# A change to a kernel

A Trainium2 kernel in raw Bass. Each change is traced through the code before it is run; then its result is given, and at the end why.

## The inputs

From the reference program:

~~~python
kernel_name = 'mk_decoder_preln_d4_seqx_r8_a0a6e4'
~~~

The reference program's inputs, by name, type and shape:

~~~text
x: float32 [16, 128, 128]
ctx_1024: float32 [16, 128, 128]
fside_SxS2_0: float32 [128, 128]
L0_attn_W_attn: float32 [128, 384]
L0_attn_W_proj: float32 [128, 128]
L0_xattn_ifgate_w: float32 [16, 384]
L0_xattn_ifgate_b: float32 [16]
L0_xattn_outnorm_w: float32 [128]
L0_ffn_w_gate: float32 [128, 8]
L0_ffn_w_noise: float32 [128, 8]
L0_ffn_Wd: float32 [8, 128, 64]
L0_ffn_bd: float32 [8, 64]
L0_ffn_Wu: float32 [8, 64, 128]
L0_ffn_bu: float32 [8, 128]
L1_attn_rotation_params: float32 [16, 8]
L1_attn_entangle_params: float32 [16, 8]
L1_xattn_ln_g: float32 [128]
L1_xattn_ln_b: float32 [128]
L1_xattn_cln_g: float32 [128]
L1_xattn_cln_b: float32 [128]
L1_xattn_Wq: float32 [128, 1024]
L1_xattn_Wkv: float32 [128, 128]
L1_xattn_Wo: float32 [1024, 128]
L1_xattn_Wff1: float32 [128, 1024]
L1_xattn_Wff2: float32 [512, 128]
L1_ffn_W1: float32 [512, 128]
L1_ffn_b1: float32 [512]
L1_ffn_W2: float32 [128, 512]
L1_ffn_b2: float32 [128]
L1_ffn_scale: float32 []
L2_attn_W_in: float32 [128, 512]
L2_attn_conv_w: float32 [256, 1, 4]
L2_attn_conv_b: float32 [256]
L2_attn_W_x: float32 [256, 96]
L2_attn_W_dt: float32 [64, 256]
L2_attn_b_dt: float32 [256]
L2_attn_A_log: float32 [256, 16]
L2_attn_D_param: float32 [256]
L2_attn_W_out: float32 [256, 128]
L2_xattn_W_q: float32 [128, 1024]
L2_xattn_W_k: float32 [128, 1024]
L2_xattn_W_v: float32 [128, 1024]
L2_xattn_W_out: float32 [1024, 128]
L2_xattn_b_out: float32 [128]
L2_ffn_w_gate: float32 [352, 128]
L2_ffn_w_up: float32 [352, 128]
L2_ffn_w_down: float32 [128, 352]
L3_attn_Wq: float32 [128, 512]
L3_attn_bq: float32 [512]
L3_attn_Wk: float32 [128, 512]
L3_attn_bk: float32 [512]
L3_attn_Wv: float32 [128, 512]
L3_attn_bv: float32 [512]
L3_attn_Wo: float32 [512, 128]
L3_attn_bo: float32 [128]
L3_attn_alpha: float32 [8, 64]
L3_attn_aug_param: float32 [1, 8, 64]
L3_attn_ln_scale: float32 [128]
L3_attn_ln_bias: float32 [128]
L3_xattn_w: float32 [1, 1, 128]
L3_xattn_u: float32 [1, 1, 128]
L3_ffn_gate_w: float32 [14, 128]
L3_ffn_w1: float32 [14, 128, 256]
L3_ffn_b1: float32 [14, 256]
L3_ffn_w2: float32 [14, 256, 128]
L3_ffn_b2: float32 [14, 128]
~~~

## The kernel

This version passes the check below. Parts that the changes do not touch are left out, as marked.

~~~python
from contextlib import ExitStack
import numpy as np
import concourse.bass as bass
from concourse import mybir
from concourse.alu_op_type import AluOpType as ALU
F32 = mybir.dt.float32
BF16 = mybir.dt.bfloat16
I32 = mybir.dt.int32
ACT = mybir.ActivationFunctionType
AX = mybir.AxisListType
P = 128
NB = 16
D = 128
QUAD = 4
NQ = NB // QUAD
TOK = NB * P
QT = QUAD * P
# ... lines 18 to 26 stand in the diff
                     wv=(128, 64), wo=(128, 1024), wff1=(128, 1024), wff2=(128, 512)),
    "l1_ffn": dict(w1=(128, 512), b1=(128, 4), w2=(128, 512), b2=(1, 128), scale=(128, 1)),
    "l2_mamba": dict(w_in=(128, 512), conv_w=(128, 8), conv_b=(128, 2), w_x=(128, 256), w_dt=(128, 256),
# ... lines 30 to 41 left out
    for name, (rows, cols) in LAYOUT[group].items():
# ... lines 43 to 45 left out
def whole(x):
    return isinstance(x, int)
def after(eng, sem, value):
    if whole(value) and value <= 0:
        return
    eng.wait_ge(sem, value)
def heads4(ap):
    return ap.rearrange("p (h k) -> p h k", h=4)
def along(ap, shape):
    return ap.unsqueeze(len(ap.shape)).broadcast_to(shape)
def bodies(eng, body):
    body(0, 0)
    with eng.Fori(0, NB // 2 - 1) as i:
        body(i, 1)
        body(i, 2)
    body(0, NB - 1)
    body(0, NB)
class Scope:
    def __init__(self, nc, G, tag):
        self.nc, self.G, self.tag, self.stack, self.sems = nc, G, tag, ExitStack(), []
# ... lines 66 to 71 left out
    def sb(self, name, shape, dt=F32):
        return self.stack.enter_context(self.nc.sbuf_tensor(f"{self.tag}_{name}", shape, dt))
    def sem(self, name):
        handle = self.nc.alloc_semaphore(f"{self.tag}_{name}")
        self.sems.append(handle)
        return handle
# ... lines 78 to 87 left out
class Link:
    def __init__(self, eng, sem, base=0):
        self.eng, self.sem, self.base, self.n = eng, sem, base, 0
    def __call__(self, ins):
        self.n += 1
        ins.then_inc(self.sem, 1)
        self.eng.wait_ge(self.sem, self.base + self.n)
    def note(self, ins):
        self.n += 1
        ins.then_inc(self.sem, 1)
    def catch(self):
        self.eng.wait_ge(self.sem, self.base + self.n)
def row_stats(nc, s, src, eps):
# ... lines 101 to 106 left out
    neg_half = s.sb("neg_half", [P, NB])
    own, ready, rstd, exponent = s.sem("stats_own"), s.sem("var_ready"), s.sem("rstd"), s.sem("exponent")
    def stats_of(dve, half):
        bs = slice(HALF * half, HALF * (half + 1))
        link = Link(dve, own, (HALF + 6) * half)
# ... lines 112 to 120 left out
        nc.vector.tensor_scalar(ve[:, bs], apart2, 1.0 / D, eps, ALU.mult, ALU.add).then_inc(ready, 1)
        link(nc.vector.tensor_scalar(mean[:, bs], both, 0.5, None, ALU.mult))
    def rstd_of(pool, half):
        bs = slice(HALF * half, HALF * (half + 1))
        if half == 0:
            nc.gpsimd.memset(neg_half[:], -0.5).then_inc(exponent, 1)
        pool.wait_ge(exponent, 1)
        pool.wait_ge(ready, half + 1)
        nc.gpsimd.tensor_tensor(rs[:, bs], ve[:, bs], neg_half[:, bs], ALU.pow).then_inc(rstd, 1)
    return mean, rs, rstd, stats_of, rstd_of
def layernorm(nc, G, tag, weights, src=None, outT=None, eps=1e-5, gT=None, bT=None, also=None, fetch=None):
    src = src or (lambda b: G.x[:, b, :])
    outT = G.xnT if outT is None else outT
    spent, G.spent = G.spent, []
    for handle in G.cleared:
        nc.release_semaphore(handle)
    G.cleared = []
    with Scope(nc, G, f"ln_{tag}") as s:
        mean, rs, rstd, stats_of, rstd_of = row_stats(nc, s, src, eps)
        normed, turned, stored = (s.sem(n) for n in ("normed", "turned", "stored"))
        block = s.block()
        @block.sync
        def _(sp):
            if fetch:
                for group in EARLY:
                    sp.wait_ge(G.loaded[group], 16)
                sp.dma_start(G.pack[fetch], G.aps[fetch]).then_inc(G.loaded[fetch], 16)
            clear_spent(nc, G, sp, spent)
            if weights:
                sp.wait_ge(G.loaded[weights], 16)
        @block.vector
        def _(dve):
            stats_of(dve, 0)
            stats_of(dve, 1)
            for b in range(NB):
                if b % (NB // 2) == 0:
                    dve.wait_ge(rstd, 1 + b // (NB // 2))
                view, dst = src(b), G.xn[:, b, :]
                if len(view.shape) == 3:
                    dst = dst.rearrange("p (h d) -> p h d", h=view.shape[1])
                nc.vector.tensor_scalar(dst, view, mean[:, b:b + 1], rs[:, b:b + 1], ALU.subtract, ALU.mult)\
                  .then_inc(normed, 1)
            if also:
                dve.wait_ge(G.loaded[weights], 16)
                also(dve)
        @block.gpsimd
        def _(pool):
            for half in range(2):
                rstd_of(pool, half)
        @block.tensor
        def _(pe):
            for q in range(NQ):
                pe.wait_ge(normed, QUAD * (q + 1))
                for j in range(QUAD):
                    mm = nc.tensor.transpose(G.ps[:, q, j * P:(j + 1) * P], G.xn[:, q * QUAD + j, :], G.c["ident"])
                mm.then_inc(turned, 1)
        @block.scalar
        def _(act):
            for q in range(NQ):
                act.wait_ge(turned, q + 1)
                dst, bank = outT[:, q * QUAD:(q + 1) * QUAD, :], heads4(G.ps[:, q, :])
                if gT is None:
                    nc.scalar.copy(dst, bank).then_inc(stored, 1)
                else:
                    nc.scalar.activation(dst, bank, ACT.Identity, bias=bT, scale=gT).then_inc(stored, 1)
# ... lines 186 to 191 left out
        self.scale, self.q_scale, self.b_out = scale, q_scale, b_out
        self.mask, self.bias, self.on_keys = mask, bias, on_keys
def attention(nc, G, cfg):
# ... lines 195 to 200 left out
    with Scope(nc, G, cfg.tag) as s:
        q_sb = s.sb("q", [P, 2, cfg.q_cols])
        k_sb = s.sb("k", [P, 2, cfg.k_cols])
        v_sb = s.sb("v", [P, 2, cfg.v_cols]) if cfg.v_cols else None
        src = s.sb("src", [P, 2, P])
        k_one = s.sb("k_one", [P, 2, 512]) if narrow else None
# ... lines 207 to 210 left out
        row_sum = s.sb("row_sum", [P, 2, 16])
# ... lines 212 to 222 left out
        bank = lambda *ns: [G.ps[:, n, :] for n in ns]
        if narrow:
            S, T, PB, EB = bank(0, 1), bank(2, 3), bank(5, 6), bank(7)
        elif cfg.bias:
            S, T, PB, EB = bank(0), bank(2), bank(3, 6), bank(1, 7)
        else:
            S, T, PB, EB = bank(0, 1), bank(2), bank(3, 6), bank(7)
# ... lines 230 to 244 left out
        block = s.block()
# ... lines 246 to 474 left out
            def stage(b, slot):
                if cfg.q_scale is None:
                    nc.gpsimd.tensor_copy(src[:, slot, :], cfg.kvT[:, b, :]).then_inc(src_ready, 1)
                else:
                    nc.gpsimd.tensor_copy(k_sb[:, slot, :], cfg.kvT[:, b, :]).then_inc(k_copied, 1)
                    pool.wait_ge(k_copied, b + 1)
                    nc.gpsimd.tensor_tensor(q_sb[:, slot, :], k_sb[:, slot, :], cfg.q_scale.broadcast_to([P, P]), ALU.mult)\
                      .then_inc(src_ready, 1)
# ... lines 483 to 512 left out
        own = s.sem("own")
# ... lines 514 to 516 left out
        attention(nc, G, Heads(tag="l1_attn", dv=8, narrow=True, v_cols=0, kvT=G.xnT, proj=[], end=[], reader={}, w={},
                               q_scale=q_scale[:]))
# ... lines 519 to 536 left out
        gate = s.sb("gate", [P, 2, QT])
        hidden = s.sb("hidden", [P, CH, QT])
        made, gated, multiplied, out_made, added = (s.sem(n) for n in ("made", "gated", "multiplied", "out_made", "added"))
        block = s.block()
# ... lines 541 to 561 left out
        def _(act):
            with act.Fori(0, NQ) as q:
                for c in range(CH):
                    act.wait_ge(made, CH * q + c + 1)
                    if c < 2:
                        act.wait_ge(multiplied, CH * q)
                    else:
                        act.wait_ge(multiplied, CH * q + c - 1)
                    nc.scalar.activation(gate[:, c % 2, :], G.ps[:, 2 * (c % 2), :], ACT.Silu).then_inc(gated, 1)
        @block.vector
        def _(dve):
            with dve.Fori(0, NQ) as q:
                for c in range(CH):
                    dve.wait_ge(gated, CH * q + c + 1)
                    dve.wait_ge(out_made, q)
                    nc.vector.tensor_tensor(hidden[:, c, :], gate[:, c % 2, :], G.ps[:, 2 * (c % 2) + 1, :],
                                            ALU.mult).then_inc(multiplied, 1)
                dve.wait_ge(out_made, q + 1)
                x = G.x[:, bass.ds(q * QUAD, QUAD), :]
                nc.vector.tensor_tensor(x, x, heads4(G.ps[:, 4, :]), ALU.add).then_inc(added, 1)
# ... lines 582 to 593 left out
        zeroed, shifted, staged, low1, low2, w1_set, w2_set, h_made, gelued, out_made, added = (
            s.sem(n) for n in ("zeroed", "shifted", "staged", "low1", "low2", "w1_set", "w2_set", "h_made", "gelued",
                               "out_made", "added"))
        block = s.block()
        @block.sync
        def _(sp):
            sp.wait_ge(zeroed, 1)
            sp.dma_start(moved[1:K, :, :], G.xn[0:K - 1, :, :]).then_inc(shifted, 16)
# ... lines 602 to 654 left out
                    nc.vector.scalar_tensor_tensor(w1[:, slot, :], G.ps[:, 0, :], w["scale"], w["w1"], ALU.mult,
                                                   ALU.add).then_inc(w1_set, 1)
                    dve.wait_ge(low2, b + 1)
                    after(dve, out_made, b - 1)
                    nc.vector.scalar_tensor_tensor(w2[:, slot, :], G.ps[:, 1, :], w["scale"], w["w2"], ALU.mult,
                                                   ALU.add).then_inc(w2_set, 1)
# ... lines 661 to 665 left out
        def _(act):
            def body(i, k):
                b, slot = 2 * i + k, k % 2
                if whole(b) and b >= NB:
                    return
                act.wait_ge(h_made, b + 1)
                after(act, out_made, b - 1)
                for c in range(4):
                    ins = nc.scalar.activation(hT[:, slot, c * P:(c + 1) * P], G.ps[:, 2 + slot, c * P:(c + 1) * P],
                                               ACT.Gelu, bias=w["b1"][:, c:c + 1])
                ins.then_inc(gelued, 1)
            bodies(act, body)
# ... lines 678 to 680 left out
        bias = s.sb("bias", [P, 16, P])
        own = s.sem("own")
        def prepare(dve):
            for h in range(16):
                nc.vector.tensor_scalar(bias[:, h, :], w["bias"], 2.0 ** -(h + 1), None, ALU.mult).then_inc(own, 1)
# ... lines 686 to 694 left out
    link = Link(dve, own)
# ... lines 696 to 699 left out
    same, rank, more, keep = (work[:, j, :, :] for j in range(4))
# ... lines 701 to 706 left out
    flat = lambda a: a.rearrange("p b e -> p (b e)")
# ... lines 708 to 715 left out
def l0_moe(nc, G):
    w = G.w["l0_moe"]
    E, CH = 8, 4
    layernorm(nc, G, "l0_moe", "l0_moe")
    with Scope(nc, G, "l0_moe") as s:
# ... lines 721 to 724 left out
        gates = s.sb("gates", [P, NB, E])
# ... lines 726 to 733 left out
        block = s.block()
# ... lines 735 to 737 left out
                mm = nc.tensor.matmul(G.ps[:, 0, b * E:(b + 1) * E], G.xnT[:, b, :], w["wg"], start=True, stop=True)
# ... lines 739 to 741 left out
                mm = nc.tensor.transpose(G.ps[0:E, 4 + b // 4, (b % 4) * P:(b % 4 + 1) * P], gates[:, b, :], G.c["ident"])
# ... lines 743 to 754 left out
                        nc.tensor.matmul(G.ps[:, 2 * (c % 2) + 1, :], G.c["sel_e"][:, c * P:(c + 1) * P],
                                         gatesT[:, bass.ds(q * QUAD, QUAD), :], start=True, stop=True).then_inc(made, 1)
# ... lines 757 to 767 left out
        def _(act):
# ... lines 769 to 773 left out
            with act.Fori(0, NQ // 2) as i:
                for k in range(2):
                    q = 2 * i + k
                    for c in range(CH):
# ... lines 778 to 780 left out
                        nc.scalar.activation(hidden[:, c % 2, :], G.ps[:, 2 * (c % 2), :], ACT.Relu,
                                             bias=w["bd"][:, c:c + 1]).then_inc(relued, 1)
        @block.vector
        def _(dve):
# ... lines 785 to 795 left out
            with dve.Fori(0, NQ // 2) as i:
                for k in range(2):
# ... lines 798 to 805 left out
                    nc.vector.tensor_tensor(x, x, heads4(G.ps[:, 4, :]), ALU.add).then_inc(added, 1)
        @block.gpsimd
        def _(pool):
            pool.wait_ge(gatesT_set, 1)
            with pool.Fori(0, NQ // 2) as i:
                for k in range(2):
                    q = 2 * i + k
                    pool.wait_ge(out_made, 2 * i)
                    nc.gpsimd.tensor_copy(gatesT_q[:, k, :].rearrange("p (b t) -> p b t", b=QUAD),
                                          gatesT[:, bass.ds(q * QUAD, QUAD), :]).then_inc(staged, 1)
def l0_mlstm(nc, G):
    w = G.w["l0_mlstm"]
    H, DH, CAP = 8, 16, 15.0
# ... lines 819 to 885 stand in the diff
                if step == 0:
                    after(pe, o_read, b - 1)
# ... lines 888 to 891 left out
                mm.then_inc(summed, 1)
            def body(i, k):
                b, slot = 2 * i + k, k % 2
                now, before = not whole(b) or b < NB, not whole(b) or b > 0
                for step in range(2):
# ... lines 897 to 904 stand in the diff
                                         start=True, stop=False, skip_group_check=True)
# ... lines 906 to 952 stand in the diff
                    return
                for step in range(2):
                    t = 2 * b + step
                    act.wait_ge(e_made, t + 1)
                    after(act, multiplied, t - 1)
                    for g in range(4):
                        h = 4 * step + g
# ... lines 960 to 982 stand in the diff
                for step in range(2):
                    t = 2 * b + step
                    if now:
                        dve.wait_ge(exped, t + 1)
                        dve.wait_ge(s_made, t + 1)
# ... lines 988 to 1022 stand in the diff
    layernorm(nc, G, "l2_mamba", "l2_mamba", fetch="l3_moe")
    with Scope(nc, G, "l2_mamba") as s:
        A = s.sb("A", [P, 2, NS])
# ... lines 1026 to 1047 left out
        block = s.block()
        bank4 = lambda n: heads4(G.ps[:, n, :])
        @block.tensor
        def _(pe):
            with pe.Fori(0, NQ) as q:
                tokens = G.xnT[:, bass.ds(q * QUAD, QUAD), :]
# ... lines 1054 to 1086 left out
                        nc.tensor.matmul(G.ps[:, 4 + half, :], G.c["ident"], hc[:, n % 2, half, :], start=n == 0,
                                         stop=n == NS - 1).then_inc(y_summed, 1)
# ... lines 1089 to 1136 left out
        def _(dve):
# ... lines 1138 to 1142 left out
            with dve.Fori(0, NQ) as q:
                link = Link(dve, own, 1 + PER * q)
                for half in range(2):
# ... lines 1146 to 1150 left out
                    for t in range(1, 4):
                        ins = nc.vector.scalar_tensor_tensor(out, xp[:, half, :, t:t + P], tap(t), out, ALU.mult, ALU.add)
# ... lines 1153 to 1215 left out
    flat = lambda a: a.rearrange("p n k -> p (n k)")
    scaled, size, count = (w[:, 0:n * FP4] for w in work)
    scale, inverse = (m[:, 0:n] for m in small)
    blocks = lambda a: a.rearrange("p (n k) -> p n k", k=FP4)
    link(v.tensor_reduce(scale, src, AX.X, ALU.max, apply_absolute_value=True))
# ... lines 1221 to 1246 left out
        gate = s.sb("gate", [P, 2, I])
        hid = s.sb("hid", [P, QUAD, I])
# ... lines 1249 to 1253 left out
        block = s.block()
        group = G.pack["l2_ffn"]
# ... lines 1256 to 1300 left out
                    mm = nc.tensor.transpose(G.ps[:, 0, j * P:(j + 1) * P], xq[:, j, :], G.c["ident"])
# ... lines 1302 to 1352 left out
    H, DH, CH = 8, 64, 4
    layernorm(nc, G, "l3_attn", "l3_attn")
    with Scope(nc, G, "l3_attn") as s:
        decay = s.sb("decay", [P, CH])
        rest = s.sb("rest", [P, CH])
        rest_bv = s.sb("rest_bv", [P, CH])
        keep = s.sb("keep", [P, CH, QUAD, P])
        q_sb = s.sb("q", [P, CH, QT])
# ... lines 1361 to 1375 left out
        block = s.block()
# ... lines 1377 to 1388 left out
                    mm = nc.tensor.matmul(G.ps[0:H, 4, :], w["heads"][:, c * H:(c + 1) * H], qk[:, c, :], start=c == 0,
                                          stop=c == CH - 1)
# ... lines 1391 to 1398 left out
                    mm = nc.tensor.transpose(G.ps[0:H, 5, j * P:(j + 1) * P], probs[:, j, :], G.c["ident"])
# ... lines 1400 to 1404 left out
                    nc.tensor.matmul(G.ps[:, 7, :], G.c["sel_e"][:, c * P:(c + 1) * P], probsT[:], start=True, stop=True)\
# ... lines 1406 to 1480 left out
        mean, rs, rstd, stats_of, rstd_of = row_stats(nc, s, lambda b: G.xn[:, b, :], 1e-6)
        own = s.sem("own")
        block = s.block()
        @block.gpsimd
        def _(pool):
            for half in range(2):
                rstd_of(pool, half)
# ... lines 1488 to 1502 left out
    W = P + 2
# ... lines 1504 to 1506 left out
        keep = s.sb("keep", [P, QUAD, W])
# ... lines 1508 to 1514 left out
        den = s.sb("den", [P, QUAD, P])
        wkv = s.sb("wkv", [P, 2, QUAD, P])
        (own, zeroed, ew_set, keep_set, r_set, cur_set, kv_set, scanned, wkv_set, turned, added) = (s.sem(n) for n in (
            "own", "zeroed", "ew_set", "keep_set", "r_set", "cur_set", "kv_set", "scanned", "wkv_set", "turned", "added"))
        block = s.block()
# ... lines 1520 to 1524 left out
        def _(act):
            nc.scalar.activation(r[:], G.xnT[:], ACT.Sigmoid).then_inc(r_set, 1)
            nc.scalar.activation(ew[:], w["w"], ACT.Exp).then_inc(ew_set, 1)
            act.wait_ge(zeroed, 1)
            def body(q, slot, i):
                keys = G.ctxT[:, bass.ds(q * QUAD, QUAD), :]
                act.wait_ge(wkv_set, 2 * i)
                nc.scalar.activation(ek[:, slot, :, 1:1 + P], keys, ACT.Exp)
                nc.scalar.activation(cur[:, slot, :, :], keys, ACT.Exp, bias=w["u"]).then_inc(cur_set, 1)
            pairs(act, body)
        @block.gpsimd
        def _(pool):
            nc.gpsimd.memset(ek[:], 0.0)
            nc.gpsimd.memset(ekv[:], 0.0).then_inc(zeroed, 1)
            pool.wait_ge(zeroed, 1)
            def body(q, slot, i):
                values = G.ctxT[:, bass.ds(q * QUAD, QUAD), :]
                pool.wait_ge(cur_set, q + 1)
                nc.gpsimd.tensor_tensor(ekv[:, slot, :, 1:1 + P], ek[:, slot, :, 1:1 + P], values, ALU.mult)
                nc.gpsimd.tensor_tensor(cur_v[:, slot, :, :], cur[:, slot, :, :], values, ALU.mult).then_inc(kv_set, 1)
            pairs(pool, body)
# ... lines 1546 to 1577 left out
        def _(pe):
            def body(q, slot, i):
                pe.wait_ge(wkv_set, q + 1)
                pe.wait_ge(added, 2 * i)
                for j in range(QUAD):
                    mm = nc.tensor.transpose(G.ps[:, slot, j * P:(j + 1) * P], wkv[:, slot, j, :], G.c["ident"])
                mm.then_inc(turned, 1)
            pairs(pe, body)
def l3_moe(nc, G):
    w = G.w["l3_moe"]
    E, CH = 14, 2
    layernorm(nc, G, "l3_moe", "l3_moe")
    with Scope(nc, G, "l3_moe") as s:
# ... lines 1591 to 1594 left out
        gates = s.sb("gates", [P, NB, E])
# ... lines 1596 to 1602 left out
        block = s.block()
# ... lines 1604 to 1606 left out
                mm = nc.tensor.matmul(G.ps[:, 0, b * E:(b + 1) * E], G.xnT[:, b, :], w["gate"], start=True, stop=True)
# ... lines 1608 to 1610 left out
                mm = nc.tensor.transpose(G.ps[0:E, 4 + b // 4, (b % 4) * P:(b % 4 + 1) * P], gates[:, b, :], G.c["ident"])
# ... lines 1612 to 1657 left out
        def _(dve):
# ... lines 1659 to 1679 left out
            with dve.Fori(0, NQ) as q:
                for e in range(E):
                    dve.wait_ge(y_made, E * q + e + 1)
                    dve.wait_ge(summed, QUAD * (E * q + e))
                    for j in range(QUAD):
                        b = q * QUAD + j
                        nc.vector.scalar_tensor_tensor(G.xn[:, b, :], G.ps[:, 4 + e % 2, j * P:(j + 1) * P],
                                                       gates[:, b, e:e + 1], G.xn[:, b, :], ALU.mult, ALU.add)\
                          .then_inc(summed, 1)
                quad = bass.ds(q * QUAD, QUAD)
                dve.wait_ge(summed, QUAD * E * (q + 1))
                nc.vector.tensor_scalar(G.xn[:, quad, :], G.xn[:, quad, :], 100.0, -100.0, ALU.min, ALU.max)\
                  .then_inc(clipped, 1)
                dve.wait_ge(clipped, q + 1)
                nc.vector.tensor_tensor(G.x[:, quad, :], G.x[:, quad, :], G.xn[:, quad, :], ALU.add).then_inc(added, 1)
# ... lines 1695 to 1701 stand in the diff
            sp.dma_start(G.pack[group], aps[group]).then_inc(G.loaded[group], 16)
# ... lines 1703 to 1718 stand in the diff
        block = s.block()
        @block.sync
        def _(sp):
            sp.dma_start(out, G.x[:]).then_inc(stored, 16)
            sp.wait_ge(stored, 16)
SUBLAYERS = [l0_attn, l0_mlstm, l0_moe, l1_attn, l1_xattn, l1_ffn, l2_mamba, l2_xattn, l2_ffn, l3_attn, l3_rwkv, l3_moe]
class State:
    def __init__(self):
        self.pack, self.w, self.loaded, self.spent, self.cleared = {}, {}, {}, [], []
def program(nc, aps, out, sublayers=None):
    stack = ExitStack()
    with stack:
        G = State()
        def sb(name, shape, dt=F32):
            return stack.enter_context(nc.sbuf_tensor(name, shape, dt))
        G.x = sb("x", [P, NB, D])
        G.xn = sb("xn", [P, NB, D])
        G.xnT = sb("xnT", [P, NB, P])
# ... lines 1737 to 1749 stand in the diff
        for group in LAYOUT:
            cols, total = spans(group)
            if group in EARLY:
# ... lines 1753 to 1759 left out
        G.c = G.w["const"]
        G.c["ones_row"] = G.ones[0:1, 0:P]
        G.ps = stack.enter_context(nc.psum_tensor("ps", [P, 8, 512], F32))
# ... lines 1763 to 1768 left out
def constants():
    t = np.arange(P)
    n_values = 256 - 16 + 1
    values = 1.0 - np.power(np.linspace(0.0, 1.0, n_values, dtype=np.float32), np.float32(1.0 / np.e))
    values = np.concatenate([np.ones(15, np.float32), values.astype(np.float32)])
    back = t[:, None] - t[None, :]
# ... lines 1775 to 1789 stand in the diff
def by_feature(v, rows=P):
    return v.reshape(-1, rows).T
# ... lines 1792 to 1795 left out
def laid_out(a):
    wa = a["L0_attn_W_attn"]
# ... lines 1798 to 1805 stand in the diff
    L["l1_attn"] = dict(rot=a["L1_attn_rotation_params"].reshape(D, 1), ent=a["L1_attn_entangle_params"].reshape(D, 1))
    wkv = a["L1_xattn_Wkv"]
# ... lines 1808 to 1822 left out
    heads = np.zeros((P, 4, 8))
# ... lines 1824 to 1834 left out
def packed(group, arrays):
    cols, total = spans(group)
    out = np.zeros((P, total), np.float32)
    for name, (rows, lo, hi) in cols.items():
        out[0:rows, lo:hi] = arrays[name]
    return out
def host_arrays(a):
    a = {k: np.asarray(v) for k, v in a.items()}
    arrays = {g: packed(g, v) for g, v in laid_out(a).items()}
    ctx = a["ctx_1024"]
    arrays["x"] = np.ascontiguousarray(a["x"].transpose(1, 0, 2))
    arrays["ctxT"] = np.ascontiguousarray(ctx.transpose(2, 0, 1))
# ... lines 1847 to 1855 stand in the diff
    from concourse.bass_utils import run_bass_kernel_spmd
    nc = bacc.Bacc("TRN2", target_bir_lowering=False, num_devices=1)
    arrays = host_arrays(inputs)
    aps = {n: nc.dram_tensor(f"in_{n}", a.shape, F32, kind="ExternalInput").ap() for n, a in arrays.items()}
# ... lines 1860 to 1863 left out
~~~

## The check

Each version is built for the chip and then run in the instruction-level simulator with its race detector on. The run must end, and the outputs must be finite and agree with the reference within bounds. A version can fail by a data race, a semaphore race, a deadlock, NaN or inf, wrong values, a read of memory that it has not written, or a refusal by the build. The simulator fills memory that was never written with NaN and refuses most reads of bytes that still belong to an earlier tile.

## Change 1, to the kernel above

~~~diff
--- before.py
+++ after.py
@@ -18,9 +18,9 @@
 NEG = -1.0e30
 LAYOUT = {
     "const": dict(ident=(128, 128), mask_qk=(128, 128), mask_kq=(128, 128), decay=(128, 128),
-                  heads=(128, 16), sel16=(128, 256), keep=(8, TOK), drop=(8, TOK), sel_e=(8, 512), pairs=(128, 8), rows3=(96, 32)),
+                  heads=(128, 16), heads16=(128, 8), sel_e=(8, 512), pairs=(128, 8), rows3=(96, 32)),
     "l0_attn": dict(wq=(128, 128), wk=(128, 128), wv=(128, 128), wo=(128, 128)),
-    "l0_mlstm": dict(wi=(128, 24), wf=(128, 24), bi=(8, 1), bf=(8, 1), gain=(128, 128)),
+    "l0_mlstm": dict(wg=(128, 48), bias=(128, 2), gain=(128, 128)),
     "l0_moe": dict(wg=(128, 8), wd=(128, 512), bd=(128, 4), wu=(128, 512), bu=(8, 128)),
     "l1_attn": dict(rot=(128, 1), ent=(128, 1)),
     "l1_xattn": dict(ln_g=(128, 1), ln_b=(128, 1), cln_g=(128, 1), cln_b=(128, 1), wq=(128, 1024), wkk=(128, 128),
@@ -819,67 +819,51 @@
     W = DH + 1
     layernorm(nc, G, "l0_mlstm", "l0_mlstm")
     with Scope(nc, G, "l0_mlstm") as s:
-        k_sb = s.sb("k", [64, 2, 512])
-        q_sb = s.sb("q", [64, 2, 512])
-        bias15 = s.sb("bias15", [H, 2])
-        gate_i = s.sb("gate_i", [H, TOK])
-        gate_f = s.sb("gate_f", [H, TOK])
-        cs = s.sb("cs", [H, TOK])
-        a_row = s.sb("a_row", [H, TOK])
-        neg_m = s.sb("neg_m", [H, NB, P])
-        floor_row = s.sb("floor_row", [H, TOK])
-        a_col = s.sb("a_col", [P, NB, H])
-        floor_col = s.sb("floor_col", [P, NB, H])
+        bias15 = s.sb("bias15", [P, 2])
+        wkv = s.sb("wkv", [P, 2 * H])
+        gain = s.sb("gain", [P, D])
+        zeros = s.sb("zeros", [P, P])
+        gates = s.sb("gates", [P, 2, NB, H])
+        gate_i, gate_f = s.sb("gate_i", [P, P]), s.sb("gate_f", [P, P])
+        cs = s.sb("cs", [P, P])
+        a_row = s.sb("a_row", [P, P])
+        neg_m = s.sb("neg_m", [P, P])
+        floor_row = s.sb("floor_row", [P, P])
+        cols = s.sb("cols", [P, 3, NB, H])
+        a_col, m_col, floor_col = (cols[:, n, :, :] for n in range(3))
+        k_one, q_one = s.sb("k_one", [P, 2, P]), s.sb("q_one", [P, 2, P])
+        m_one = s.sb("m_one", [P, 2, H])
+        q_head = s.sb("q_head", [P, 2, 512])
         decay = s.sb("decay", [P, 2, 512])
         weights = s.sb("weights", [P, 2, 512])
-        sums = s.sb("sums", [P, NB, H, W])
-        den = s.sb("den", [P, NB, H])
-        ms = s.sb("ms", [P, NB, H])
-        rrms = s.sb("rrms", [P, NB, H])
-        (bias_set, gates_made, gates_read, e_set, logs_set, own, m_set, d_set, floor_set, a_turned, f_turned, a_copied,
-         f_copied, k_loaded0, k_loaded1, q_made, q_set, e_made, s_made, exped, multiplied, summed, o_read, ms_set,
-         rrms_set) = (s.sem(n) for n in (
-             "bias_set", "gates_made", "gates_read", "e_set", "logs_set", "own", "m_set", "d_set", "floor_set",
-             "a_turned", "f_turned", "a_copied", "f_copied", "k_loaded0", "k_loaded1", "q_made", "q_set", "e_made",
-             "s_made", "exped", "multiplied", "summed", "o_read", "ms_set", "rrms_set"))
-        k_loaded = (k_loaded0, k_loaded1)
+        den, ms, rrms = (s.sb(n, [P, H]) for n in ("den", "ms", "rrms"))
+        neg_half = s.sb("neg_half", [P, H])
+        hid, square = s.sb("hid", [P, H, DH]), s.sb("square", [P, H, DH])
+        (wkv_set, gates_made, gates_copied, gates_turned, gates_set, logs_set, own, rows_set, floor_set, cols_turned,
+         cols_set, staged, m_staged, q_ready, e_made, s_made, exped, multiplied, summed, o_read, ms_set, rrms_set,
+         added, exponent) = (s.sem(n) for n in (
+             "wkv_set", "gates_made", "gates_copied", "gates_turned", "gates_set", "logs_set", "own", "rows_set",
+             "floor_set", "cols_turned", "cols_set", "staged", "m_staged", "q_ready", "e_made", "s_made", "exped",
+             "multiplied", "summed", "o_read", "ms_set", "rrms_set", "added", "exponent"))
         block = s.block()
-        @block.sync
-        def _(sp):
-            def body(i, k):
-                b, slot = 2 * i + k, k % 2
-                if whole(b) and b >= NB:
-                    return
-                after(sp, s_made, 2 * (b - 1))
-                sp.dma_start(k_sb[:, slot, :], G.aps["ctx_heads"][b]).then_inc(k_loaded[slot], 16)
-            bodies(sp, body)
         @block.tensor
         def _(pe):
-            with pe.Fori(0, NQ) as q:
-                quad = bass.ds(q * QUAD, QUAD)
-                pe.wait_ge(gates_read, 2 * q)
-                for bank, wg in ((0, w["wi"]), (1, w["wf"])):
-                    for n, tokens in enumerate((G.xnT, G.ctxT, G.ctxT)):
-                        mm = nc.tensor.matmul(G.ps[0:H, bank, :], wg[:, n * H:(n + 1) * H], tokens[:, quad, :],
-                                              start=n == 0, stop=n == 2)
-                mm.then_inc(gates_made, 1)
-            pe.wait_ge(own, 2)
+            pe.wait_ge(wkv_set, 1)
             for b in range(NB):
-                mm = nc.tensor.transpose(G.ps[:, 2, b * H:(b + 1) * H], a_row[:, b * P:(b + 1) * P], G.c["ident"][0:H, 0:H])
-            mm.then_inc(a_turned, 1)
+                out = G.ps[:, 6, b * 2 * H:(b + 1) * 2 * H]
+                nc.tensor.matmul(out, G.xnT[:, b, :], w["wg"][:, 0:2 * H], start=True, stop=False)
+                mm = nc.tensor.matmul(out, G.ctxT[:, b, :], wkv[:], start=False, stop=True)
+            mm.then_inc(gates_made, 1)
+            pe.wait_ge(gates_copied, 1)
+            for n in range(2):
+                mm = nc.tensor.transpose(G.ps[:, 7, n * P:(n + 1) * P], gates[:, n, :, :].rearrange("p b h -> p (b h)"),
+                                         G.c["ident"])
+            mm.then_inc(gates_turned, 1)
+            pe.wait_ge(rows_set, 1)
             pe.wait_ge(floor_set, 1)
-            for b in range(NB):
-                mm = nc.tensor.transpose(G.ps[:, 3, b * H:(b + 1) * H], floor_row[:, b * P:(b + 1) * P],
-                                         G.c["ident"][0:H, 0:H])
-            mm.then_inc(f_turned, 1)
-            pe.wait_ge(a_copied, 1)
-            pe.wait_ge(f_copied, 1)
-            def project(b):
-                pe.wait_ge(q_set, b) if not whole(b) or b else None
-                for j in range(4):
-                    mm = nc.tensor.matmul(G.ps[0:64, 6, j * P:(j + 1) * P], G.c["sel16"][:, j * 64:(j + 1) * 64],
-                                          G.xnT[:, b, :], start=True, stop=True)
-                mm.then_inc(q_made, 1)
+            for n, row in enumerate((a_row, neg_m, floor_row)):
+                mm = nc.tensor.transpose(G.ps[:, 6, n * P:(n + 1) * P], row[:], G.c["ident"])
+            mm.then_inc(cols_turned, 1)
             def times_v(b, step, slot):
                 t = 2 * b + step
                 pe.wait_ge(multiplied, t + 1)
@@ -897,8 +881,8 @@
                     t = 2 * b + step
                     if now:
                         if step == 0:
-                            pe.wait_ge(q_set, b + 1)
-                            pe.wait_ge(k_loaded[slot], 16 * (i + 1) if slot == 0 and k < 2 else 16 * (i + k // 2 + 1))
+                            pe.wait_ge(m_staged, b + 1)
+                            pe.wait_ge(staged, b + 1)
                         after(pe, exped, t - 1)
                         nc.tensor.matmul(G.ps[:, step, :], G.ident_bf[:],
                                          G.mask_kq_bf[:].unsqueeze(1).broadcast_to([P, 4, P]),
@@ -906,47 +890,40 @@
                         for g in range(4):
                             h = 4 * step + g
                             mm = nc.tensor.matmul(G.ps[:, step, g * P:(g + 1) * P],
-                                                  G.c["ident"][0:H, h:h + 1].broadcast_to([H, P]), neg_m[:, b, :],
+                                                  m_one[:, slot, h:h + 1].broadcast_to([P, P]), G.c["ident"],
                                                   start=False, stop=True, skip_group_check=True)
                         mm.then_inc(e_made, 1)
+                        pe.wait_ge(q_ready, t + 1)
                         after(pe, multiplied, t - 1)
-                        rows = slice(32 * step, 32 * step + 32)
-                        for g in range(4):
-                            mm = nc.tensor.matmul(G.ps[:, 2 + step, g * P:(g + 1) * P],
-                                                  k_sb[rows, slot, g * P:(g + 1) * P], q_sb[rows, slot, g * P:(g + 1) * P],
-                                                  start=True, stop=True)
-                        mm.then_inc(s_made, 1)
+                        nc.tensor.matmul(G.ps[:, 2 + step, :], k_one[:, slot, :], q_head[:, step, :], start=True, stop=True)\
+                          .then_inc(s_made, 1)
                     if step == 0 and before:
                         times_v(b - 1, 1, 1 - slot)
                     if step == 1 and now:
                         times_v(b, 0, slot)
-                        if not whole(b) or b + 1 < NB:
-                            project(b + 1)
-            project(0)
             bodies(pe, body)
         @block.scalar
         def _(act):
-            act.wait_ge(bias_set, 1)
-            with act.Fori(0, NQ) as q:
-                act.wait_ge(gates_made, q + 1)
-                nc.scalar.activation(gate_i[:, bass.ds(q * QT, QT)], G.ps[0:H, 0, :], ACT.Tanh, bias=bias15[:, 0:1],
-                                     scale=1.0 / CAP).then_inc(gates_read, 1)
-                nc.scalar.activation(gate_f[:, bass.ds(q * QT, QT)], G.ps[0:H, 1, :], ACT.Tanh, bias=bias15[:, 1:2],
-                                     scale=1.0 / CAP).then_inc(gates_read, 1)
-            act.wait_ge(gates_read, 2 * NQ)
-            nc.scalar.activation(gate_f[:], gate_f[:], ACT.Exp, scale=-CAP).then_inc(e_set, 1)
-            act.wait_ge(e_set, 1)
+            act.wait_ge(gates_made, 1)
+            nc.scalar.copy(gates[:].rearrange("p g b h -> p b g h"),
+                           G.ps[:, 6, 0:2 * H * NB].rearrange("p (b g h) -> p b g h", b=NB, g=2)).then_inc(gates_copied, 1)
+            act.wait_ge(gates_turned, 1)
+            act.wait_ge(wkv_set, 1)
+            for n, gate in enumerate((gate_f, gate_i)):
+                nc.scalar.activation(gate[:], G.ps[:, 7, (1 - n) * P:(2 - n) * P], ACT.Tanh, bias=bias15[:, 1 - n:2 - n],
+                                     scale=1.0 / CAP).then_inc(gates_set, 1)
+            act.wait_ge(gates_set, 1)
+            nc.scalar.activation(gate_f[:], gate_f[:], ACT.Exp, scale=-CAP).then_inc(gates_set, 1)
+            act.wait_ge(gates_set, 3)
             nc.scalar.activation(gate_f[:], gate_f[:], ACT.Ln, bias=1.0).then_inc(logs_set, 1)
-            act.wait_ge(d_set, 1)
+            act.wait_ge(rows_set, 1)
             nc.scalar.activation(floor_row[:], floor_row[:], ACT.Exp).then_inc(floor_set, 1)
-            act.wait_ge(a_turned, 1)
-            nc.scalar.copy(a_col[:].rearrange("p b h -> p (b h)"), G.ps[:, 2, 0:NB * H]).then_inc(a_copied, 1)
-            act.wait_ge(f_turned, 1)
-            nc.scalar.copy(floor_col[:].rearrange("p b h -> p (b h)"), G.ps[:, 3, 0:NB * H]).then_inc(f_copied, 1)
-            act.wait_ge(a_copied, 1)
-            def take_q(b, slot):
-                act.wait_ge(q_made, b + 1)
-                nc.scalar.activation(q_sb[:, slot, :], G.ps[0:64, 6, :], ACT.Copy, scale=DH ** -0.5).then_inc(q_set, 1)
+            act.wait_ge(cols_turned, 1)
+            nc.scalar.copy(cols[:].rearrange("p n b h -> p (n b h)"), G.ps[:, 6, 0:3 * NB * H]).then_inc(cols_set, 1)
+            act.wait_ge(cols_set, 1)
+            def stage(b, slot):
+                nc.scalar.copy(k_one[:, slot, :], G.ctxT[:, b, :])
+                nc.scalar.copy(q_one[:, slot, :], G.xnT[:, b, :]).then_inc(staged, 1)
             def body(i, k):
                 b, slot = 2 * i + k, k % 2
                 if whole(b) and b >= NB:
@@ -960,23 +937,51 @@
                         ins = nc.scalar.activation(decay[:, step, g * P:(g + 1) * P], G.ps[:, step, g * P:(g + 1) * P],
                                                    ACT.Exp, bias=a_col[:, b, h:h + 1])
                     ins.then_inc(exped, 1)
-                if not whole(b) or b + 1 < NB:
-                    take_q(b + 1, 1 - slot)
-            take_q(0, 0)
+                    if step == 0 and (not whole(b) or b + 1 < NB):
+                        after(act, s_made, 2 * b)
+                        after(act, q_ready, 2 * b)
+                        stage(b + 1, 1 - slot)
+            stage(0, 0)
             bodies(act, body)
         @block.vector
         def _(dve):
-            nc.vector.tensor_scalar(bias15[:, 0:1], w["bi"], 1.0 / CAP, None, ALU.mult)
-            nc.vector.tensor_scalar(bias15[:, 1:2], w["bf"], 1.0 / CAP, None, ALU.mult).then_inc(bias_set, 1)
+            nc.vector.memset(zeros[:], 0.0)
+            nc.vector.tensor_scalar(bias15[:], w["bias"], 1.0 / CAP, None, ALU.mult)
+            nc.vector.tensor_scalar(gain[:], w["gain"], 1.0, None, ALU.add)
+            nc.vector.tensor_tensor(wkv[:], w["wg"][:, 2 * H:4 * H], w["wg"][:, 4 * H:6 * H], ALU.add).then_inc(wkv_set, 1)
+            dve.wait_ge(wkv_set, 1)
             dve.wait_ge(logs_set, 1)
+            dve.wait_ge(gates_set, 2)
             link = Link(dve, own)
-            link(nc.vector.tensor_tensor_scan(cs[:], G.c["keep"], gate_f[:], 0.0, ALU.mult, ALU.add))
+            link(nc.vector.tensor_tensor_scan(cs[:], G.ones[:, 0:P], gate_f[:], 0.0, ALU.mult, ALU.add))
             link(nc.vector.scalar_tensor_tensor(a_row[:], gate_i[:], CAP, cs[:], ALU.mult, ALU.add))
-            flat = neg_m[:].rearrange("h b t -> h (b t)")
-            link(nc.vector.tensor_tensor_scan(flat, G.c["drop"], a_row[:], 0.0, ALU.add, ALU.max))
-            link.note(nc.vector.tensor_tensor(floor_row[:], cs[:], flat, ALU.subtract))
-            link.catch()
-            nc.vector.tensor_scalar(flat, flat, -1.0, None, ALU.mult).then_inc(d_set, 1)
+            link(nc.vector.tensor_tensor_scan(neg_m[:], zeros[:], a_row[:], NEG, ALU.add, ALU.max))
+            link(nc.vector.tensor_tensor(floor_row[:], cs[:], neg_m[:], ALU.subtract))
+            nc.vector.tensor_scalar(neg_m[:], neg_m[:], -1.0, None, ALU.mult).then_inc(rows_set, 1)
+            dve.wait_ge(cols_set, 1)
+            base, PER = link.n, 9
+            def normalize(b, slot):
+                link = Link(dve, own, base + PER * b)
+                sums = G.ps[:, 4 + slot, 0:H * W].rearrange("p (h w) -> p h w", w=W)
+                row_sum = sums[:, :, DH]
+                link(nc.vector.tensor_scalar(ms[:], row_sum, -1.0, None, ALU.mult))
+                link(nc.vector.tensor_tensor(den[:], row_sum, ms[:], ALU.max))
+                link(nc.vector.tensor_tensor(den[:], den[:], floor_col[:, b, :], ALU.max))
+                link(nc.vector.tensor_scalar(den[:], den[:], 5e-5, None, ALU.add))
+                link(nc.vector.reciprocal(den[:], den[:]))
+                nc.vector.tensor_tensor(hid[:], sums[:, :, 0:DH], along(den[:], [P, H, DH]), ALU.mult).then_inc(o_read, 1)
+                dve.wait_ge(o_read, b + 1)
+                link(nc.vector.tensor_tensor(square[:], hid[:], hid[:], ALU.mult))
+                link(nc.vector.tensor_reduce(ms[:], square[:], AX.X, ALU.add))
+                nc.vector.tensor_scalar(ms[:], ms[:], 1.0 / DH, 1e-6, ALU.mult, ALU.add).then_inc(ms_set, 1)
+            def add(b):
+                link = Link(dve, own, base + PER * b + 7)
+                dve.wait_ge(rrms_set, b + 1)
+                flat = hid[:].rearrange("p h d -> p (h d)")
+                link(nc.vector.tensor_tensor(hid[:], hid[:], along(rrms[:], [P, H, DH]), ALU.mult))
+                link(nc.vector.tensor_tensor(flat, flat, gain[:], ALU.mult))
+                nc.vector.tensor_tensor(G.x[:, b, :], G.x[:, b, :], flat, ALU.add).then_inc(added, 1)
+                dve.wait_ge(added, b + 1)
             def body(i, k):
                 b, slot = 2 * i + k, k % 2
                 now, before = not whole(b) or b < NB, not whole(b) or b > 0
@@ -988,35 +993,41 @@
                         after(dve, summed, t - 1)
                         nc.vector.tensor_tensor(weights[:, step, :], G.ps[:, 2 + step, :], decay[:, step, :], ALU.mult)\
                           .then_inc(multiplied, 1)
-                    if step == 0 and before:
+                    if before and step == 0:
                         dve.wait_ge(summed, 2 * b)
-                        nc.vector.tensor_copy(sums[:, b - 1, :, :].rearrange("p h w -> p (h w)"), G.ps[:, 5 - slot, 0:H * W])\
-                          .then_inc(o_read, 1)
+                        normalize(b - 1, 1 - slot)
+                    if before and step == 1:
+                        add(b - 1)
             bodies(dve, body)
-            dve.wait_ge(o_read, NB)
-            dve.wait_ge(f_copied, 1)
-            square = sums[:, :, :, 0:DH]
-            hid = G.xn[:].rearrange("p b (h d) -> p b h d", h=H)
-            gain = decay[:, 0, 0:D]
-            link.note(nc.vector.tensor_scalar(gain, w["gain"], 1.0, None, ALU.add))
-            row_sum = sums[:, :, :, DH]
-            link(nc.vector.scalar_tensor_tensor(den[:], row_sum, -1.0, row_sum, ALU.mult, ALU.max))
-            link(nc.vector.tensor_tensor(den[:], den[:], floor_col[:], ALU.max))
-            link(nc.vector.tensor_scalar(den[:], den[:], 5e-5, None, ALU.add))
-            link(nc.vector.reciprocal(den[:], den[:]))
-            link(nc.vector.tensor_tensor(hid, sums[:, :, :, 0:DH], along(den[:], [P, NB, H, DH]), ALU.mult))
-            link(nc.vector.tensor_tensor(square, hid, hid, ALU.mult))
-            link(nc.vector.tensor_reduce(ms[:], square, AX.X, ALU.add))
-            nc.vector.tensor_scalar(ms[:], ms[:], 1.0 / DH, 1e-6, ALU.mult, ALU.add).then_inc(ms_set, 1)
-            dve.wait_ge(rrms_set, 1)
-            link(nc.vector.tensor_tensor(hid, hid, along(rrms[:], [P, NB, H, DH]), ALU.mult))
-            link(nc.vector.tensor_tensor(G.xn[:], G.xn[:], gain.unsqueeze(1).broadcast_to([P, NB, D]), ALU.mult))
-            link(nc.vector.tensor_tensor(G.x[:], G.x[:], G.xn[:], ALU.add))
         @block.gpsimd
         def _(pool):
-            pool.wait_ge(ms_set, 1)
-            nc.gpsimd.tensor_tensor(rrms[:].rearrange("p b h -> p (b h)"), ms[:].rearrange("p b h -> p (b h)"),
-                                    G.neg_half[:], ALU.pow).then_inc(rrms_set, 1)
+            nc.gpsimd.memset(neg_half[:], -0.5).then_inc(exponent, 1)
+            pool.wait_ge(exponent, 1)
+            pool.wait_ge(cols_set, 1)
+            def stage(b, slot):
+                nc.gpsimd.tensor_copy(m_one[:, slot, :], m_col[:, b, :]).then_inc(m_staged, 1)
+            def body(i, k):
+                b, slot = 2 * i + k, k % 2
+                now, before = not whole(b) or b < NB, not whole(b) or b > 0
+                for step in range(2):
+                    t = 2 * b + step
+                    if now:
+                        if step == 0:
+                            pool.wait_ge(staged, b + 1)
+                        after(pool, s_made, t - 1)
+                        nc.gpsimd.tensor_tensor(heads4(q_head[:, step, :]),
+                                                q_one[:, slot, :].unsqueeze(1).broadcast_to([P, 4, P]),
+                                                along(G.c["heads16"][:, 4 * step:4 * step + 4], [P, 4, P]), ALU.mult)\
+                          .then_inc(q_ready, 1)
+                    if step == 0 and (not whole(b) or b + 1 < NB):
+                        after(pool, e_made, 2 * b)
+                        stage(b + 1, 1 - slot)
+                    if step == 0 and before:
+                        pool.wait_ge(ms_set, b)
+                        after(pool, added, b - 1)
+                        nc.gpsimd.tensor_tensor(rrms[:], ms[:], neg_half[:], ALU.pow).then_inc(rrms_set, 1)
+            stage(0, 0)
+            bodies(pool, body)
 def l2_mamba(nc, G):
     w = G.w["l2_mamba"]
     R, NS, PAD = 64, 16, 3
@@ -1695,7 +1706,10 @@
 def load(nc, G, aps):
     @G.first.sync
     def _(sp):
-        sp.dma_start(G.x[:], aps["x"]).then_inc(G.loaded["x"], 16)
+        half = NB // 2
+        for n in range(2):
+            sp.dma_start(G.x[:, n * half:(n + 1) * half, :], aps["x"][:, n * half:(n + 1) * half, :])\
+              .then_inc(G.loaded[f"x{n}"], 16)
         for group in LAYOUT:
             if group == "l3_moe":
                 continue
@@ -1703,16 +1717,13 @@
             if group == "l0_attn":
                 sp.dma_start(G.ctxT[:], aps["ctxT"]).then_inc(G.loaded["ctxT"], 16)
                 sp.dma_start(G.ctx1[:], aps["ctx1"]).then_inc(G.loaded["ctx1"], 16)
-        sp.wait_ge(G.loaded["x"], 16)
-    @G.first.vector
-    def _(dve):
-        nc.vector.memset(G.neg_half[:], -0.5)
-        nc.vector.memset(G.ones[:], 1.0)
-        dve.wait_ge(G.loaded["const"], 16)
-        nc.vector.tensor_copy(G.ident_bf[:], G.c["ident"])
-        nc.vector.tensor_copy(G.rows3_bf[:], G.c["rows3"])
-        nc.vector.tensor_copy(G.mask_qk_bf[:], G.c["mask_qk"])
-        nc.vector.tensor_copy(G.mask_kq_bf[:], G.c["mask_kq"])
+def small_constants(nc, G, dve):
+    dve.wait_ge(G.loaded["const"], 16)
+    nc.vector.memset(G.ones[:], 1.0)
+    nc.vector.tensor_copy(G.ident_bf[:], G.c["ident"])
+    nc.vector.tensor_copy(G.rows3_bf[:], G.c["rows3"])
+    nc.vector.tensor_copy(G.mask_qk_bf[:], G.c["mask_qk"])
+    nc.vector.tensor_copy(G.mask_kq_bf[:], G.c["mask_kq"])
 def store(nc, G, out):
     with Scope(nc, G, "store") as s:
         stored = s.sem("stored")
@@ -1737,13 +1748,12 @@
         G.ctxT = sb("ctxT", [P, NB, P])
         G.ctx1 = sb("ctx1", [P, NB, 8 * 17])
         G.aps = aps
-        G.neg_half = sb("neg_half", [P, P])
         G.ones = sb("ones", [P, 512])
         G.ident_bf = sb("ident_bf", [P, P], BF16)
         G.rows3_bf = sb("rows3_bf", [96, 32], BF16)
         G.mask_qk_bf = sb("mask_qk_bf", [P, P], BF16)
         G.mask_kq_bf = sb("mask_kq_bf", [P, P], BF16)
-        for name in ("x", "ctxT", "ctx1", *LAYOUT):
+        for name in ("x0", "x1", "ctxT", "ctx1", *LAYOUT):
             G.loaded[name] = stack.enter_context(nc.semaphore(f"loaded_{name}"))
         shared = sb("w_early", [P, max(sum(spans(g)[1] for g in EARLY), spans("l3_moe")[1])])
         at = 0
@@ -1775,15 +1785,12 @@
     decay = np.where(back >= 0, values[np.clip(back, 0, P - 1)], 0.0)
     later = np.where(back >= 0, 0.0, NEG)
     heads = np.repeat(np.eye(16), 8, axis=0)
-    sel16 = np.zeros((D, 4, 2, 32))
-    for d in range(D):
-        sel16[d, d // 16 % 4, d // 64, d % 16] = 1.0
+    heads16 = np.repeat(np.eye(8), 16, axis=0) / 4.0
     sel_e = np.repeat(np.eye(8), 64, axis=1)
     pairs = np.zeros((P, 8))
     pairs[2 + 2 * np.arange(8), np.arange(8)] = 1.0
-    inside = np.broadcast_to((np.arange(TOK) % P != 0)[None, :], (8, TOK))
-    return dict(ident=np.eye(P), mask_qk=later, mask_kq=later.T, decay=decay.T, heads=heads,
-                sel16=sel16.reshape(D, 256), sel_e=sel_e, pairs=pairs, rows3=np.tile(np.eye(32), (3, 1)), keep=inside * 1.0, drop=np.where(inside, 0.0, NEG))
+    return dict(ident=np.eye(P), mask_qk=later, mask_kq=later.T, decay=decay.T, heads=heads, heads16=heads16, sel_e=sel_e,
+                pairs=pairs, rows3=np.tile(np.eye(32), (3, 1)))
 def by_rows(w, rows=P):
     n = w.shape[0] // rows
     return w.reshape(n, rows, -1).transpose(1, 0, 2).reshape(rows, -1)
@@ -1798,8 +1805,7 @@
     L = {"const": constants()}
     L["l0_attn"] = dict(wq=wa[:, :128], wk=wa[:, 128:256], wv=wa[:, 256:], wo=a["L0_attn_W_proj"])
     gates = a["L0_xattn_ifgate_w"]
-    L["l0_mlstm"] = dict(wi=by_rows(gates[:8].T), wf=by_rows(gates[8:].T), bi=a["L0_xattn_ifgate_b"][:8, None],
-                         bf=a["L0_xattn_ifgate_b"][8:, None],
+    L["l0_mlstm"] = dict(wg=by_rows(gates.T), bias=np.tile(a["L0_xattn_ifgate_b"].reshape(2, 8), (1, NB)).T,
                          gain=np.broadcast_to(a["L0_xattn_outnorm_w"], (P, D)))
     L["l0_moe"] = dict(wg=a["L0_ffn_w_gate"], wd=a["L0_ffn_Wd"].transpose(1, 0, 2).reshape(D, 512),
                        bd=by_feature(a["L0_ffn_bd"]), wu=by_rows(a["L0_ffn_Wu"].reshape(512, D)), bu=a["L0_ffn_bu"])
@@ -1847,9 +1853,6 @@
     ctx1 = np.ones((P, NB, 8, 17), np.float32)
     ctx1[..., :16] = ctx.reshape(NB, P, 8, 16).transpose(1, 0, 2, 3)
     arrays["ctx1"] = ctx1.reshape(P, NB, 8 * 17)
-    by_head = np.zeros((2, 32, 4, NB, P), np.float32)
-    by_head[:, :16] = ctx.reshape(NB, P, 2, 4, 16).transpose(2, 4, 3, 0, 1)
-    arrays["ctx_heads"] = np.ascontiguousarray(by_head.reshape(64, 4, NB, P).transpose(2, 0, 1, 3)).reshape(NB, 64, 4 * P)
     return arrays
 def kernel(**inputs):
     from concourse import bacc
~~~

### Trace

1. Hunks in order.
- LAYOUT: `const` loses `sel16`, `keep`, `drop` and gains `heads16`; `l0_mlstm` becomes `wg`, `bias`, `gain`.
- `l0_mlstm` setup: the row tiles become [P, P], the DMA of `k_sb` goes, and gates use PSUM banks 6 and 7. New semaphores include `staged`, `m_staged`, `q_ready`, `added`.
- PE loop: `m_one`, `k_one`, `q_head` become operands in banks 0 to 3.
- ACT: Tanh/Exp/Ln on [P, P], and `stage` copies.
- DVE: scans, then `normalize` and `add` per block on banks 4 and 5.
- Pool: `m_one`, `q_head`, `rrms`.
- `load`: x goes in two DMAs on `x0` and `x1`. `sp.wait_ge(G.loaded["x"], 16)` and the whole `@G.first.vector` body go. A function `small_constants` is defined.
- `program`: `G.neg_half` goes and the semaphore names change.
- Host arrays: `heads16`, `wg`, `bias`, no `ctx_heads`.

2. Gates. For b=0 to 15, `G.ps[:, 6, b*16:(b+1)*16]` gets two matmuls, start then stop. The last ends at column 256, inside the 512 of a bank. The Trainium skill's PSUM page says a start clears bits over the whole bank. Each pair closes before the next opens, so no open partial sum is lost. `gates_made` reaches 1, ACT copies out and `gates_copied` releases the transposes into bank 7. The later transposes into bank 6 (384 columns) also follow `gates_copied`, so ACT's read is over.

3. Row math. Partition index is b*8+h, and `np.tile(...reshape(2, 8), (1, NB)).T` has shape [128, 2] with the same order. Input gates are n=0 at columns 0:P; `gate_f` takes (1-0)*P, the forget half, with `bias15[:, 1:2]`. Exp waits `gates_set` 1, the first activation. Ln waits 3. DVE waits `logs_set` 1 and `gates_set` 2. The scan over 128 tokens starts at 0.0, which replaces the reset by `keep`; the max scan starts at NEG, which replaces `drop`. The values agree. One operand, `G.ones[:, 0:P]`, depends on who writes `G.ones`; that is taken in step 7.

4. PE loop, slots. b=0 is slot 0, b=1 slot 1, b=14 slot 0, b=15 slot 1. `m_one[:, slot, h:h+1]` broadcast against ident gives m of the column token in every row, which is the old meaning. Could Pool overwrite `m_one` of block b-1 while it is read? `after(pool, e_made, 2 * b)` covers both steps of b-1. ACT's `stage(b + 1, ...)` waits `s_made` 2b and `q_ready` 2b, covering `k_one` and `q_one`. For b=0 the waits vanish and slot 1 is fresh. `q_head[:, step]` at t is rewritten after `s_made` t-1, the count of t-2. These are covered.

5. DVE and Pool tail. `normalize` links ms, den, den, den, reciprocal, square, reduce: 7. `add` links 2 more, so PER = 9 matches. At b=1, step 0: `summed` 2, normalize(0), `ms_set` 1, Pool waits `ms_set` 1 and raises `rrms_set` 1, and DVE takes it in step 1. `ms` is rewritten only after `rrms_set` was waited for. At b=16 the same chain ends the loop: `ms_set` 16, `rrms_set` 16, `added` 16. PE needs `q_ready` t+1 for step 1; Pool raises it after the wait on `ms_set` b, which depends only on step 0 work and times_v(b-1, 1). No circle. `row_sum` is the only PSUM input of its tensor_tensor, the second being `ms` in SBUF, so the one-PSUM-input rule holds. Pool touches only SBUF.

6. Load of x. The old text had SP wait for `G.loaded["x"]` at 16 inside the first block. The new text has
`.then_inc(G.loaded[f"x{n}"], 16)` for n=0, 1 and no wait. Who waits for x0 or x1? The printed `layernorm` vector body begins `stats_of(dve, 0)`, with `src = src or (lambda b: G.x[:, b, :])`, and no wait precedes it. Without `fetch`, its SP body waits for `G.loaded[weights]` only, and that is on SP. Part of `stats_of` (lines 112 to 120) and the head of `row_stats` are left out, but the diff does not touch them, and before the change `G.loaded` had no key `x0` or `x1`. An unchanged unconditional wait on them would have failed in the passing code. The store and the other sublayers likewise gain no such wait. So the DVE's first statistics of `G.x[:, 0, :]` and the DMA's write of 1024 columns per partition have no semaphore between them. The Trainium skill's DMA page makes the completion semaphore the only sign that data has landed, with about 2 µs of fixed cost before the bytes. Waiting later on the `l0_attn` weights does not help these first statistics either: that wait is on SP, in the same block, and nothing makes DVE wait for SP before `stats_of(dve, 0)`. A block boundary could order engines, but the old explicit SP wait, which tied the DMA to it, is gone.

7. Constants. `small_constants(nc, G, dve)` writes `G.ones`, `G.ident_bf`, `G.rows3_bf`, `G.mask_qk_bf`, `G.mask_kq_bf`. Does anything call it? No added line in the diff does, and the name is new in it, with the old writer `@G.first.vector` removed. Unchanged hidden lines could not have called an undefined name in the passing version. Then `G.ones[:, 0:P]` in the scan and `nc.tensor.matmul(G.ps[:, step, :], G.ident_bf[:], ...)` read bytes nobody wrote. This is a second fault, met in a sublayer's compute, later than the first layernorm's statistics.

8. Other removed names. `G.neg_half` was used in the old mLSTM Pool body; the new one has a local `neg_half`, and `row_stats` has its own. Use elsewhere lies in left-out lines and is not guessed at. `sel16`, `keep` and `drop` have no remaining printed reader.

9. Weighing. The mLSTM rewrite holds in its counts. The load hunk drops the explicit wait on x's DMA, and its replacement semaphores have no waiter. The unwritten constants are a second certain fault but come later. The first access at fault is DVE's read of `G.x` beside the DMA into it, so the forecast is a data race, with an unwritten read as the nearest alternative.

Verdict before the run: it fails with a data race (chance of passing: 13 in 100).

### Result

The version read memory that it had not written, or went out of bounds.

~~~text
RuntimeError: Attempt to read data for sbuf tensor ident_bf (id: 12) accessed memory that's uninitialized
~~~

## Trying a fix

Step 7 found this fault: `ident_bf` (id 12) is never written because nothing calls `small_constants`. The patch calls it from `G.first.vector`, the old writer's place, before any sublayer. It also restores the first block's waits for `x0` and `x1`, missing in step 6.

~~~diff
--- before.py
+++ after.py
@@ -1718,4 +1718,9 @@
                 sp.dma_start(G.ctxT[:], aps["ctxT"]).then_inc(G.loaded["ctxT"], 16)
                 sp.dma_start(G.ctx1[:], aps["ctx1"]).then_inc(G.loaded["ctx1"], 16)
+        for n in range(2):
+            sp.wait_ge(G.loaded[f"x{n}"], 16)
+    @G.first.vector
+    def _(dve):
+        small_constants(nc, G, dve)
 def small_constants(nc, G, dve):
     dve.wait_ge(G.loaded["const"], 16)
~~~

The first block again writes `ones`, `ident_bf`, `rows3_bf` and both masks after `const` reaches 16, and holds until both halves of x have landed. Each half has its own semaphore and a count of 16, so no new circle arises. The remaining risk is a fault in the rewritten mLSTM, which the early stop kept from running; its printed counts and slots agree, so a pass is likely. Chance of passing: 85 in 100.

The patched version passed the check.

The pass confirms that the read needed its writer back. That the first block closes before any sublayer rests on left-out lines. The `x0` and `x1` waits were not tested alone; holding that block for both halves gives up the overlap that the split could allow. Waits in `layernorm` before `stats_of(dve, 0)` and `stats_of(dve, 1)` could keep it. The forecast says the stop kept the mLSTM "from running", but the message names no instruction, and `l0_mlstm` itself reads the tile. The patched version was not run on a chip.

## Why change 1 failed

The deciding rule is that a read must follow a write; it comes from the check. Before the change, the first block's vector body set `neg_half` and `ones`, waited for `const` at 16 and filled `ident_bf`, `rows3_bf` and both masks. By the code, a chip would be harmed too: the matmul would multiply leftover SBUF bytes into the score bank, so the causal mask would be wrong (not run).

The trace in hindsight. Step 7 found the cause, but step 9 ranked it second: "but come later" rested on x's DMA being the first access at fault. The trace assumed that program order of the two faults settles which is reported. A tile with no writer fails on every schedule, while step 6 itself left open that "A block boundary could order engines".

Step 6's missing wait is real in the printed code, yet the run reported no race on `G.x`; why not is not shown. Step 6 also placed the DMA's fixed cost of about 2 µs "before the bytes". The Trainium skill's DMA page puts most of it in the receipt after the last byte, and the need for a wait does not rest on it.

No step followed what else the removed `dve.wait_ge(G.loaded["const"], 16)` guarded. In the first layernorm, PE reads `G.c["ident"]` with only a wait on `normed`. The patched version brings that wait back through `small_constants` in the first block. Nor did step 2 ask who waits for the load of `G.ctxT`, an operand of its second matmul; the old gate matmuls read it too, and the removed body had no wait for it. The printed lines show no wait on `G.loaded["ctxT"]` itself, and the left-out lines may hold one. No run shows either as a fault.

To carry over. When a change moves initialising writes out of a block body into a new function, look for its call before the first reader, and list every wait that the removed body carried. Rank a tile that has no writer at all above an access that only lacks a printed wait.
